# A change to a kernel

A Trainium2 kernel in Tile. Each change is traced through the code before it is run; then its result is given, and at the end why.

## The inputs

From the reference program:

~~~python
kernel_name = 'mk_macaron_d1_jaxref_r8_a7ddfe'
_drawn_inputs = setup_inputs
def setup_inputs(seed: int=0):
    np.random.seed(seed)
    _w = jnp.asarray
    def _L0_attn_setup():
        import jax, jax.numpy as jnp
        import numpy as np
        H = 32
        DN = 128
        DR = 64
        DV = 128
        DQ = DN + DR
        HID = 512
        NEG_INF = -1e+30
        key = jax.random.key(seed)
        k0, k1, k2, k3 = jax.random.split(key, 4)
        B, S = (4, 128)
        hidden_states = jax.random.normal(k0, (B, S, HID), dtype=jnp.float32)
        wq = jax.random.normal(k1, (HID, H * DQ), dtype=jnp.float32) * 0.02
        wkv = jax.random.normal(k2, (HID, H * (DN + DV) + DR), dtype=jnp.float32) * 0.02
        wo = jax.random.normal(k3, (H * DV, HID), dtype=jnp.float32) * 0.02
        return {'hidden_states': hidden_states, 'wq': wq, 'wkv': wkv, 'wo': wo}
    _L0_attn_in = _L0_attn_setup()
    def _L0_ffn_setup():
        import jax, jax.numpy as jnp
        import numpy as np
        BATCH, SEQ, D = (2, 256, 512)
        K, TOPK, RANK = (64, 16, 16)
        ALPHA = 32.0
        SCALING = ALPHA / RANK
        key = jax.random.key(seed)
        k1, k2, k3, k4 = jax.random.split(key, 4)
        x = jax.random.normal(k1, (BATCH, SEQ, D), dtype=jnp.float32)
        A = jax.random.normal(k2, (K, RANK, D), dtype=jnp.float32) * 0.02
        B = jax.random.normal(k3, (K, D, RANK), dtype=jnp.float32) * 0.02
        Wr = jax.random.normal(k4, (K, D), dtype=jnp.float32) * 0.02
        return {'x': x, 'A': A, 'B': B, 'Wr': Wr}
    _L0_ffn_in = _L0_ffn_setup()
    _d = {'L0_attn_hidden_states': _L0_attn_in['hidden_states'], 'L0_attn_wq': _L0_attn_in['wq'], 'L0_attn_wkv': _L0_attn_in['wkv'], 'L0_attn_wo': _L0_attn_in['wo'], 'L0_ffn_A': _L0_ffn_in['A'], 'L0_ffn_B': _L0_ffn_in['B'], 'L0_ffn_Wr': _L0_ffn_in['Wr']}
    _x0 = _d['L0_attn_hidden_states']
    _d['L0_attn_hidden_states'] = jax.random.normal(jax.random.fold_in(jax.random.key(seed), 1), (4, 256, 512), dtype=_x0.dtype)
    del _x0
    return _d
def setup_inputs(seed=0):
    import zlib
    import numpy as np
    out = dict(_drawn_inputs(seed))
    spreads = {}
    factors = {'L0_attn_wq': 4.189, 'L0_ffn_A': 2.73, 'L0_ffn_Wr': 2.896}
    for name, (base, spread) in spreads.items():
        noise = np.random.default_rng([zlib.crc32(name.encode()), seed]).standard_normal(out[name].shape)
        drawn = base * np.exp(spread * noise) if base else spread * noise
        out[name] = jnp.asarray(drawn.astype(out[name].dtype))
    for name, factor in factors.items():
        out[name] = (out[name] * factor).astype(out[name].dtype)
    return out
~~~

## The kernel

This version passes the check below. Parts that the changes do not touch are left out, as marked.

~~~python
import heapq
from contextlib import ExitStack
import concourse.bass as bass
import concourse.tile as tile
from concourse import mybir
from concourse._compat import with_exitstack
from concourse.masks import make_identity
F32 = mybir.dt.float32
AF = mybir.ActivationFunctionType
ALU = mybir.AluOpType
AX = mybir.AxisListType
P = 128
B, S, D = 4, 256, 512
N = B * S
NT = N // P
DC = D // P
H, DN, DR, DV = 32, 128, 64, 128
DQ = DN + DR
HG = 2
NG = H // HG
E, R = 64, 16
KR = E * R
KC = KR // P
SCALE = DQ ** -0.5
EPS = 1e-5
MASKED = -1e30
TAKEN = -3e38
# ... lines 28 to 39 left out
):
    nc = tc.nc
    const = ctx.enter_context(tc.tile_pool(name="const", bufs=1))
    small = ctx.enter_context(tc.tile_pool(name="small", bufs=4))
    scratch = ctx.enter_context(
        tc.tile_pool(name="scratch", bufs=1, space=bass.MemoryType.DRAM)
    )
    turning = ctx.enter_context(
        tc.tile_pool(name="turning", bufs=3, space=bass.MemoryType.DRAM)
    )
    xscope = ctx.enter_context(ExitStack())
    xpool = xscope.enter_context(tc.tile_pool(name="xop", bufs=1))
    vpool = xscope.enter_context(tc.tile_pool(name="wv", bufs=1))
    ps_mm = ctx.enter_context(tc.tile_pool(name="ps_mm", bufs=5, space=bass.MemoryType.PSUM))
    ps_s = ctx.enter_context(tc.tile_pool(name="ps_s", bufs=1, space=bass.MemoryType.PSUM))
    ps_t = ctx.enter_context(tc.tile_pool(name="ps_t", bufs=2, space=bass.MemoryType.PSUM))
    x = const.tile([P, NT, D], F32, tag="x", name="x")
    def load_x(ts):
        for t in ts:
            nc.sync.dma_start(x[:, t, :], x_in[t * P : (t + 1) * P, :])
    load_x((0, 1))
    wr_sb = const.tile([P, DC, E], F32, tag="wr", name="wr_sb")
    nc.sync.dma_start(wr_sb, wr_t.rearrange("(c p) e -> p c e", p=P))
    ident = const.tile([P, P], F32, tag="ident", name="ident")
    make_identity(nc, ident)
    eps = const.tile([P, 1], F32, tag="eps", name="eps")
    nc.gpsimd.memset(eps, EPS)
    warm = const.tile([P, 1], F32, tag="warm", name="warm")
    nc.scalar.activation(warm, eps, AF.Sqrt)
    zeros = const.tile([P, P], F32, tag="zeros", name="zeros")
    nc.vector.memset(zeros, 0.0)
    idle = ps_s.tile([P, 512], F32, tag="s", name="idle")
    for _ in range(14):
        nc.tensor.matmul(idle[:, 0:P], lhsT=zeros, rhs=zeros, start=True, stop=True)
    def norm_stats(ts, name):
        n = len(ts)
        mv = small.tile([P, n, 2], F32, tag="mv", name=f"mv_{name}")
        for j, t in enumerate(ts):
            st = small.tile([P, nc.vector.BN_STATS_DIM], F32, tag="st", name=f"st_{name}_{t}")
            tc.keep_in_program_order(nc.vector.bn_stats(out=st, in_=x[:, t, :]))
            nc.vector.bn_aggr(out=mv[:, j, :], in_=st)
        std = small.tile([P, n], F32, tag="std", name=f"std_{name}")
        nc.scalar.activation(std, mv[:, :, 1], AF.Sqrt, bias=eps)
        minus = small.tile([P, n], F32, tag="minus", name=f"minus_{name}")
        nc.scalar.mul(minus, mv[:, :, 0], -1.0)
        rstd = small.tile([P, n], F32, tag="rstd", name=f"rstd_{name}")
        nc.vector.reciprocal(rstd, std)
        bias = small.tile([P, n], F32, tag="bias", name=f"bias_{name}")
# ... lines 88 to 90 left out
    def normed(pool, ts, name, made=None):
        made = made or [pool.tile([P, D], F32, tag="xn", name=f"xn_{name}_{t}") for t in ts]
        for t, xn, (rstd, bias) in zip(ts, made, norm_stats(ts, f"{name}_{ts[0]}")):
            nc.scalar.activation(xn, x[:, t, :], AF.Identity, bias=bias, scale=rstd)
        return made
    def turned_x(xn, name):
        pt = ps_t.tile([P, DC, P], F32, tag="pt", name=f"ptx_{name}")
        for c in range(DC):
            nc.tensor.transpose(pt[:, c, :], xn[:, c * P : (c + 1) * P], ident)
        return pt
    STEPS = (
# ... lines 102 to 109 left out
    STEPS_LATE = (
# ... lines 111 to 118 left out
    READS = (
        (0, 0, 0), (1, 1, 0), (0, 1, 0), (0, 1, 1), (1, 1, 1), (0, 0, 1), (1, 0, 0), (1, 1, 2)
    )
    LAST = (3, 4, 5, 6)
# ... lines 123 to 137 left out
    def right_sums(eng, t, b11, b12, b21, b22, late=None, pinned=False):
        right, pieces = right_pieces(t, b11, b12, b21, b22)
        late = late or eng
        for piece, on in zip(pieces, (eng, eng, late, late)):
            made = piece(on)
            if pinned:
                tc.keep_in_program_order(made)
                pinned = False
        return right
    def right_pieces(t, b11, b12, b21, b22):
        sums = ((b12, b12, b11), (t[0], b22, b12), (t[1], t[0], b11), (t[2], b21, t[0]))
        pieces = [lambda eng, of=of: eng.tensor_tensor(*of, ALU.subtract) for of in sums]
        return (
            {"M1": b11, "M2": b21, "M3": b22, "M4": t[2], "M5": b12, "M6": t[0], "M7": t[1]},
            pieces,
        )
    def seven(product, read, name, steps=STEPS):
        banks = {}
        for m, b, first, reads in steps:
            if first:
                banks[b] = ps_mm.tile([P, 512], F32, tag="mm", name=f"{name}_{b}")
            product(m, banks[b], first)
            for r in reads:
                read(r, banks[b])
            yield
    def take(steps, n):
        for _ in range(n):
            next(steps, None)
    A_AT = {"M5": 0, "M6": 1, "M7": 2, "M4": 3}
    A_GIVEN = {"M1": (0, 0), "M2": (1, 0), "M3": (1, 1)}
    kept_a = scratch.tile([P, 4, 2, 512], F32, tag="kept_a", name="kept_a")
    kept_b = scratch.tile([P, 4, 4, 256], F32, tag="kept_b", name="kept_b")
    a_v = a_t.rearrange("(c p) k -> p c k", p=P)
    b_v = b_t.rearrange("(c p) d -> p c d", p=P)
    def a_block(k, n):
        return slice(2 * k, 2 * k + 2), slice(512 * n, 512 * n + 512)
    def b_block(k, n):
        return slice(4 * k, 4 * k + 4), slice(256 * n, 256 * n + 256)
    def load_experts(scope, name, side, eng, between):
        pool = scope.enter_context(
            tc.tile_pool(name=f"{name}_w", bufs=1, side=side, reuse_waits="tile")
        )
        b_sb = pool.tile([P, KC, D], F32, tag="b", name=f"b_{name}")
        bt = pool.tile([P, 3, 4, 256], F32, tag="bt", name=f"bt_{name}")
        a_sb = pool.tile([P, DC, KR], F32, tag="a", name=f"a_{name}")
        at = pool.tile([P, 3, 2, 512], F32, tag="at", name=f"at_{name}")
# ... lines 184 to 195 left out
        def keep():
            nc.sync.dma_start(kept_a[:, 0], a_of[1])
            nc.sync.dma_start(kept_a[:, 1:4].rearrange("p t c k -> p (t c k)"), at.rearrange("p t c k -> p (t c k)"))
            nc.sync.dma_start(kept_b[:, 0], b_of[1])
            nc.sync.dma_start(kept_b[:, 1:4].rearrange("p t c d -> p (t c d)"), bt.rearrange("p t c d -> p (t c d)"))
# ... lines 201 to 205 left out
    def load_kept(pool, of, m):
        kept, view, block, shape = (
            (kept_a, a_v, a_block, [P, 2, 512]) if of == "a" else (kept_b, b_v, b_block, [P, 4, 256])
        )
        to = pool.tile(shape, F32, tag=f"{of}_{m}", name=f"{of}_f2_{m}", bufs=1)
        if m in A_GIVEN:
            c, e = block(*A_GIVEN[m])
            nc.sync.dma_start(to, view[:, c, e])
        else:
            nc.sync.dma_start(to, kept[:, A_AT[m]])
        return to
    def ffn(name, pairs, a_sums, b_sums, after, late, aside=None):
        with ExitStack() as scope:
            work = scope.enter_context(
                tc.tile_pool(name=f"{name}_work", bufs=2, side="right", reuse_waits="tile")
            )
            def gates(n, ps):
                sc = work.tile([P, E], F32, tag="sc", name=f"sc_{n}")
                nc.vector.tensor_copy(sc, ps[:, 0:E])
                top = work.tile([P, 8], F32, tag="top", name=f"top_{n}")
                nc.vector.max(out=top, in_=sc)
                left = work.tile([P, E], F32, tag="left", name=f"left_{n}")
# ... lines 228 to 230 left out
                top2 = work.tile([P, 8], F32, tag="top2", name=f"top2_{n}")
                nc.vector.max(out=top2, in_=left)
                left2 = work.tile([P, E], F32, tag="left2", name=f"left2_{n}")
# ... lines 234 to 236 left out
                nmax = work.tile([P, 1], F32, tag="nmax", name=f"nmax_{n}")
# ... lines 238 to 240 left out
                gate = work.tile([P, E], F32, tag="gate", name=f"gate_{n}", bufs=4)
                den = work.tile([P, 1], F32, tag="den", name=f"den_{n}")
# ... lines 243 to 245 left out
                rden = work.tile([P, 1], F32, tag="rden", name=f"rden_{n}")
# ... lines 247 to 249 left out
            def prepare(pair):
# ... lines 251 to 253 left out
                xt = work.tile([P, 2, DC, P], F32, tag="fxT", name=f"fxT_{n}")
# ... lines 255 to 257 left out
                xs = work.tile([P, 4, 2, P], F32, tag="fxs", name=f"fxs_{n}")
# ... lines 259 to 270 left out
                for i, t in enumerate(pair):
                    ps = ps_mm.tile([P, 512], F32, tag="mm", name=f"pr_{name}_{t}")
# ... lines 273 to 282 left out
            def hidden(pair, left, hgs):
                n = f"{name}_{pair[0]}"
                hg = hgs[pair] = work.tile([P, 2, KR], F32, tag="hg", name=f"hg_{n}")
                def product(m, ps, first):
                    for c in range(2):
                        nc.tensor.matmul(
                            ps,
                            lhsT=left[m][:, c, :],
                            rhs=a_right[m][:, c, :],
                            start=first and c == 0,
                            stop=c == 1,
                            skip_group_check=True,
                        )
                def read(r, ps):
                    i, j, adds = READS[r]
                    to = hg[:, i, j * 512 : (j + 1) * 512]
                    if adds == 1:
                        nc.vector.tensor_tensor(to, to, ps, ALU.add)
                    elif adds:
                        nc.vector.tensor_copy(to, ps)
                    else:
                        nc.scalar.copy(to, ps)
# ... lines 305 to 308 left out
            def gated(hg, gate, pinned):
                ek = E // 2
                for j in range(2):
                    for i in range(2):
                        to = hg[:, i, j * 512 : (j + 1) * 512].rearrange("p (e r) -> p e r", r=R)
                        of = gate[i][:, j * ek : (j + 1) * ek].unsqueeze(2)
                        made = nc.gpsimd.tensor_tensor(
                            to, to, of.to_broadcast([P, ek, R]), ALU.mult
                        )
                        if pinned:
                            tc.keep_in_program_order(made)
            def turned(pair, hg):
                n = f"{name}_{pair[0]}"
                hgT = work.tile([P, 2, KC, P], F32, tag="hgT", name=f"hgT_{n}")
                hs = work.tile([P, 3, 4, P], F32, tag="hs", name=f"hs_{n}", bufs=1)
                s1, s2, s4 = (hs[:, i] for i in range(3))
                a11, a12, a21, a22 = (hgT[:, i, j : j + 4] for i in range(2) for j in (0, 4))
                for i, j in ((0, 0), (1, 0), (1, 1), (0, 1)):
                    pool, tag = (ps_t, "pt") if i or j else (ps_s, "s")
                    pt = pool.tile([P, 4, P], F32, tag=tag, name=f"pth_{n}_{i}_{j}")
# ... lines 329 to 345 left out
                def product(m, ps, first):
                    for c in range(4):
                        nc.tensor.matmul(
                            ps[:, 0:256],
                            lhsT=left[m][:, c, :],
                            rhs=b_right[m][:, c, :],
                            start=first and c == 0,
                            stop=c == 3,
                            skip_group_check=True,
                        )
                def read(r, ps):
                    i, j, _ = READS[r]
                    to = x[:, pair[i], j * 256 : (j + 1) * 256]
                    nc.vector.tensor_tensor(to, to, ps[:, 0:256], ALU.add)
# ... lines 360 to 416 left out
    OUTER = {"M1": 0, "M2": 1, "M7": 2, "M4": 3, "M5": 4, "M3": 5, "M6": 6}
    INNER = {"M1": 0, "M2": 1, "M7": 2, "M4": 3, "M5": 4, "M6": 5, "M3": 6}
    xop = [xpool.tile([P, 7, S], F32, tag=f"x{o}", name=f"xop_{o}") for o in range(7)]
    early = [xop[o][:, 6] for o in (6, 5)]
    def inner_sums(o, eng, between=None):
        blocks = [xop[o][:, i] for i in range(4)]
        if o < 2:
            blocks[2] = early[o]
        left_sums(
            eng,
            [xop[o][:, i] for i in (4, 5, 6, 2)],
            *blocks,
            pinned=o > 1,
            between=between,
        )
    def last_outer():
        for of, i in ((early[1], 2), (xop[1][:, 3], 3)):
            tc.keep_in_program_order(
                nc.gpsimd.tensor_tensor(xop[5][:, i], of, xop[6][:, i], ALU.subtract)
            )
# ... lines 437 to 467 left out
    def right_sums_of(p):
        tiles = {}
        def load():
            w = tiles["w"] = opool.tile([P, HG, 512], F32, tag="w", name=f"wo_{p}", bufs=1)
            nc.sync.dma_start(w, wo_v[:, p * HG : (p + 1) * HG, :])
        def one(i):
            w = tiles["w"]
            if i == 0:
                tiles["t"] = opool.tile([P, 3, 256], F32, tag="t", name=f"to_{p}", bufs=1)
            t = [tiles["t"][:, k] for k in range(3)]
            b11, b12, b21, b22 = (
                w[:, k, n * 256 : (n + 1) * 256] for k in range(2) for n in range(2)
            )
            to, a, b = ((b12, b12, b11), (t[0], b22, b12), (t[1], t[0], b11), (t[2], b21, t[0]))[i]
            nc.gpsimd.tensor_tensor(to, a, b, ALU.subtract)
        def keep():
            to = kept_right[p // 4][:, p % 4]
            nc.sync.dma_start(to[:, 0], tiles["w"][:, 0, 256:512])
            nc.sync.dma_start(to[:, 1:4], tiles["t"])
        return load, [lambda i=i: one(i) for i in range(4)], keep
    def two_levels(pool, bufs, name, blocks):
        t, right = {}, {}
        at = {"M1": (0, 0), "M5": (0, 1), "M2": (1, 0), "M3": (1, 1)}
        inner = {"M1": 0, "M5": 1, "M2": 2, "M3": 3, "M6": 4, "M7": 5, "M4": 6}
        def made(m):
            t[m] = pool.tile([P, 7, P], F32, tag="w", name=f"{name}_{m}", bufs=bufs)
            right[m] = {n: t[m][:, i] for n, i in inner.items()}
            if m == "M1":
                right["M7"] = right["M1"]
            return t[m]
        def load(m):
            made(m)
            for i, view in enumerate(blocks(*at[m])):
                nc.sync.dma_start(t[m][:, i : i + 3 : 2], view)
        def less(to, a, b):
            return nc.gpsimd.tensor_tensor(to, a, b, ALU.subtract)
        def plain(m):
            return t[m][:, 0:4]
# ... lines 506 to 517 left out
    FIRST_SUMS = ("T", "M1", "M2", "M6o", "M6", "M5", "M3", "M4o")
    weights = {}
    def begin_qk(p):
        weights["qk", p] = two_levels(
            qkpool,
            7,
            f"wqk_{p}",
            lambda k, n: [view[:, 2 * k : 2 * k + 2, p * HG + n, 0:DN] for view in (wq_v, wk_v)],
        )
    def begin_v(k):
        weights["v", k] = two_levels(
            vpool,
            6,
            f"wv_{k}",
            lambda c, n: [wv_v[:, 2 * c : 2 * c + 2, (2 * k + n) * HG + j] for j in range(HG)],
        )
    def load_all(key):
        for m in ("M1", "M5", "M2", "M3"):
            weights[key][1](m)
    def sum_all(key, pinned=False):
        sums = weights[key][2]
        for name in FIRST_SUMS:
            for one in sums[name]:
                made = one()
                if pinned:
                    tc.keep_in_program_order(made)
                    pinned = False
# ... lines 545 to 560 left out
    def right_pool(scope, name):
        return scope.enter_context(
            tc.tile_pool(name=name, bufs=2, side="right", reuse_waits="tile")
        )
# ... lines 565 to 568 left out
    work = right_pool(attention, "work")
    pairs = right_pool(attention, "pairs")
    mask = pairs.tile([P, 3, P], F32, tag="mask", name="mask", bufs=1)
# ... lines 572 to 584 left out
    BLOCK = ((0, 3), (1, 2))
    def chain(*parts):
        for part in parts:
            yield from part
    def make_qk(p):
# ... lines 590 to 592 left out
        dst = qks[p] = pairs.tile([P, 4, 2, 512], F32, tag="qk", name=f"qk_{p}")
        def part(blocks, r):
            i, j, _ = READS[r]
            return dst[:, blocks, j, i * S : (i + 1) * S]
        def stage(ms, read, name):
            def product(n, ps, first):
                for i, m in enumerate(ms):
                    nc.tensor.matmul(
                        ps[:, i * S : (i + 1) * S],
                        lhsT=right[m][n],
                        rhs=xop[OUTER[m]][:, INNER[n]],
                        start=first and i == 0,
                        stop=True,
                        skip_group_check=True,
                    )
            def read_all(r, ps):
                read(r, ps[:, 0 : len(ms) * S].rearrange("p (m s) -> p m s", s=S))
            yield from seven(product, read_all, f"pqk_{p}_{name}")
        one, base = slice(1, 2), slice(3, 4)
        def add(to, of, ps):
            nc.vector.tensor_tensor(to, of, ps, ALU.add)
        def m1(r, ps):
            to = part(base, r)
            if READS[r][2]:
                add(to, to, ps)
            else:
                nc.scalar.copy(to, ps)
        def onto_copy(blocks):
            def read(r, ps):
                to = part(blocks, r)
                add(to, to if READS[r][2] else part(base, r).to_broadcast(to.shape), ps)
            return read
        def onto(blocks):
            def read(r, ps):
                to = part(blocks, r)
                add(to, to, ps if ps.shape == to.shape else ps.to_broadcast(to.shape))
            return read
        def m47(r, ps):
            two = part(slice(2, 3), r)
            if READS[r][2]:
                both = part(slice(1, 3), r)
                add(both, both, ps)
            else:
                add(two, part(base, r), ps[:, 1:2])
                nc.scalar.copy(part(one, r), ps[:, 0:1])
            if r in LAST:
                nc.gpsimd.tensor_tensor(part(one, r), part(one, r), two, ALU.add)
# ... lines 640 to 654 left out
    vbuf = pairs.tile([P, 6, HG, 512], F32, tag="v", name="vbuf", bufs=1)
    def v_of(p, j, t):
        k, n = divmod(p, 2)
        half, t = divmod(t, 4)
        slot = 2 + 2 * (k % 2) + half if n else half
        return vbuf[:, slot, j, t * P : (t + 1) * P]
# ... lines 661 to 666 left out
            def product(n, ps, first):
                for i, m in enumerate(ms):
                    for t in range(2):
                        nc.tensor.matmul(
                            ps[:, i * S + t * P : i * S + (t + 1) * P],
                            lhsT=xop[OUTER[m]][:, INNER[n], t * P : (t + 1) * P],
                            rhs=right[m][n],
                            start=first and i == 0 and t == 0,
                            stop=True,
                            skip_group_check=True,
                        )
            def read_all(r, ps):
                i, j, adds = READS[r]
                def part(slots):
                    return vbuf[:, slots, j, i * S : (i + 1) * S]
                of = ps[:, 0 : len(ms) * S].rearrange("p (m s) -> p m s", s=S)
                read(part, adds, of, r)
# ... lines 684 to 687 left out
        def add(to, of, ps):
            nc.vector.tensor_tensor(to, of, ps, ALU.add)
        def m1(part, adds, ps, r):
            if adds:
                add(part(one), part(one), ps)
            else:
                nc.scalar.copy(part(one), ps)
        def onto_copy(slots):
            def read(part, adds, ps, r):
                to = part(slots)
                add(to, to if adds else part(one).to_broadcast(to.shape), ps)
            return read
        def onto(slots):
            def read(part, adds, ps, r):
                to = part(slots)
                add(to, to, ps if ps.shape == to.shape else ps.to_broadcast(to.shape))
            return read
        def m47(part, adds, ps, r):
            if adds:
                both = part(slice(1, u + 2, u))
                add(both, both, ps)
            else:
                add(part(two), part(one), ps[:, 1:2])
                nc.scalar.copy(part(second), ps[:, 0:1])
            if r in LAST:
                nc.gpsimd.tensor_tensor(part(second), part(second), part(two), ALU.add)
# ... lines 714 to 737 left out
    LEFT_AT = {"M1": 0, "M7": 1, "M2": 2, "M4": 3, "M5": 4, "M6": 5, "M3": 6}
    RIGHT_AT = {"M5": 0, "M6": 1, "M7": 2, "M4": 3}
    GIVEN = {"M1": (0, 0), "M2": (1, 0), "M3": (1, 256)}
    kept_left = [
        scratch.tile([P, 4, 7, 512], F32, tag=f"left_{k}", name=f"left_{k}") for k in range(NG // 4)
    ]
    kept_right = [
        scratch.tile([P, 4, 4, 256], F32, tag=f"right_{k}", name=f"right_{k}") for k in range(NG // 4)
    ]
    def keep_first(p):
        nc.sync.dma_start(kept_left[p // 4][:, p % 4, 0], attns[p][:, 0, 0:512])
    def left_sums_of(p):
        tiles = {}
# ... lines 751 to 753 left out
        def one(i):
            if i == 0:
                tiles["s"] = hold.tile([P, 3, 512], F32, tag="so", name=f"so_{p}", bufs=1)
            s = [tiles["s"][:, k] for k in range(3)]
            o, a, b, op = (
                (s[0], a21, a22, ALU.add),
                (s[1], s[0], a11, ALU.subtract),
                (s[2], a12, s[1], ALU.subtract),
                (a21, a11, a21, ALU.subtract),
            )[i]
            eng.tensor_tensor(o, a, b, op)
        def keep(parts):
            blocks = attns[p].rearrange("p j (h t) -> p (j h) t", h=2)
            for i in parts:
                nc.sync.dma_start(to[:, i], blocks[:, i] if i < 4 else tiles["s"][:, i - 4])
        return [lambda i=i: one(i) for i in range(4)], keep
    def keep_last(p):
        blocks = attns[p].rearrange("p j (h t) -> p (j h) t", h=2)
        nc.sync.dma_start(kept_left[p // 4][:, p % 4, 2:4], blocks[:, 2:4])
    outer = {}
    OUT_ORDER = ("M1", "M2", "M6", "M5", "M3", "M7", "M4")
    IN_ORDER = ("M1", "M2", "M6", "M5", "M7", "M3", "M4")
    stream = {}
    def out_products():
        operands, tiles = {}, {}
        L_AT = {"M1": 0, "M7": 1, "M2": 2, "M4": 3, "M5": 4, "M6": 5, "M3": 6}
        R_AT = {"M1": 0, "M5": 1, "M2": 2, "M3": 3, "M6": 4, "M7": 5, "M4": 6}
        SUMS = (
# ... lines 782 to 790 left out
        def from_dram(k, g):
            m, of = OUT_ORDER[k // 4], k % 4
            of_g = slice(2 * g, 2 * g + 2)
            left = kept_left[of][:, of_g, LEFT_AT[m]]
            if m in GIVEN:
                h, d = GIVEN[m]
                h += 8 * of + 4 * g
                return left, wo_v[:, h : h + 3 : 2, d : d + 256]
            return left, kept_right[of][:, of_g, RIGHT_AT[m]]
        def load_first(g, bufs=7):
            of_l, of_r = from_dram(0, g)
            if g == 0:
                free = [
                    qkpool.tile([P, 7, P], F32, tag="w", name=f"o_first_{i}", bufs=bufs)
# ... lines 805 to 815 left out
        def sums_first(g):
            for side, (to, a, b, op) in SUMS:
                for part in tiles[0, g][2:3] if side else tiles[0, g][0:2]:
                    nc.vector.tensor_tensor(part[:, to], part[:, a], part[:, b], op)
                yield
        def load(k, groups=(0, 1)):
            m, of = OUT_ORDER[k // 4], k % 4
            if 0 in groups:
                pool, n = (outer["pool"], 1) if k > 6 and k % 4 == 3 else (stream["pool"], 3)
                tiles[k] = (
                    pool.tile([P, 2, 7, S], F32, tag="l", name=f"ol_{m}_{of}", bufs=n),
                    pool.tile([P, 2, 7, P], F32, tag="r", name=f"or_{m}_{of}", bufs=n),
# ... lines 828 to 833 left out
        def sums(k, groups=slice(0, 2)):
            for side, (to, a, b, op) in SUMS:
                of = tiles[k][side][:, groups]
                nc.vector.tensor_tensor(of[:, :, to], of[:, :, a], of[:, :, b], op)
                yield
        def operand(k, n, g, t):
            cols = slice(t * P, (t + 1) * P)
            if k == 0:
                parts = tiles[0, g]
                return parts[t][:, L_AT[n]], parts[2][:, R_AT[n]]
            left, right = tiles[k]
            return left[:, g, L_AT[n], cols], right[:, g, R_AT[n]]
        def block(i, j):
            return x[:, 4 * i : 4 * i + 4, j * 256 : (j + 1) * 256]
        def read(m, banks):
            if m == "M1":
                y = outer["pool"].tile([P, 4, 256], F32, tag="u", name="yu", bufs=1)
                outer["u"] = y
            else:
                y = outer["pool"].tile([P, 4, 256], F32, tag="y", name=f"y_{m}", bufs=1)
# ... lines 854 to 862 left out
            def add(to, of, more):
                nc.vector.tensor_tensor(to, of, more, ALU.add)
# ... lines 865 to 876 left out
                yield
            u = outer["u"]
            for to, of in {
                "M1": ((block(0, 0), u),),
                "M2": ((block(0, 0), y),),
                "M6": ((u, y), (block(0, 1), u)),
                "M5": ((block(0, 1), y), (block(1, 1), y)),
                "M3": ((block(0, 1), y),),
                "M7": ((u, y), (block(1, 0), u), (block(1, 1), u)),
                "M4": ((block(1, 0), y),),
            }[m]:
                add(to, to, of)
                yield
        def accumulators(k):
            pools = (ps_t, ps_mm, ps_t, ps_s) if k % 8 else 4 * (ps_mm,)
            tags = {ps_t: "pt", ps_mm: "mm", ps_s: "s"}
            return [
                pool.tile([P, 512], F32, tag=tags[pool], name=f"po_{OUT_ORDER[k // 4]}_{i}")
                for i, pool in enumerate(pools)
            ]
        steps = 4 * len(OUT_ORDER)
        outer["load"] = load
        load_first(0)
        yield
        load_first(1)
        yield
        yield from sums_first(0)
        reading = iter(())
        for k in range(steps):
            for ahead in range(2 + (k > 4), 3 + (k > 3)):
                if 4 < k + ahead < steps:
                    load(k + ahead)
            if k % 4 == 0:
                banks = accumulators(k)
            summing = sums(k + 1, slice(0, 1) if k == 2 else slice(0, 2)) if k + 1 < steps else iter(())
            late = sums_first(1) if k == 0 else sums(3, slice(1, 2)) if k == 3 else iter(())
            for i in range(14):
                g, (n, at) = i // 7, (IN_ORDER[i % 7], i % 7)
                if i > 2 or k > 0:
                    take(late, 2)
                if 2 <= i < 10 and k > 0 or i > 7:
                    take(summing, 1 + (k == 0))
                if i % 2 == 0:
                    take(reading, 1)
                for t in range(2):
                    cols = at % 2 * 256 + t * P
                    lhsT, rhs = operand(k, n, g, t)
                    nc.tensor.matmul(
                        banks[at // 2][:, cols : cols + P],
                        lhsT=lhsT,
                        rhs=rhs,
                        start=k % 4 == 0 and g == 0 and at % 2 == 0 and t == 0,
                        stop=True,
                        skip_group_check=True,
                    )
                yield
            tiles.pop(k, None)
            take(summing, 8)
            if k % 4 == 3:
                take(reading, 100)
                reading = read(OUT_ORDER[k // 4], banks)
        take(reading, 100)
    def probs(h, b, by_dma=True):
        n = f"{h}_{b}"
        p, j = divmod(h, HG)
        half, a = divmod(b, 2)
        qT, kT = (qks[p][:, BLOCK[half][j], i, a * S : (a + 1) * S] for i in range(2))
        ps = ps_s.tile([P, 512], F32, tag="s", name=f"ps_{n}")
        nc.tensor.matmul(ps[:, 0:P], lhsT=qT[:, 0:P], rhs=kT[:, 0:P], start=True, stop=True)
        nc.tensor.matmul(ps[:, P : 3 * P], lhsT=qT[:, P : 2 * P], rhs=kT, start=True, stop=True)
        s = work.tile([P, 3 * P], F32, tag="s", name=f"s_{n}", bufs=3)
        least = small.tile([P, 2], F32, tag="least", name=f"least_{n}")
        den = small.tile([P, 2], F32, tag="aden", name=f"aden_{n}")
        rden = small.tile([P, 2], F32, tag="arden", name=f"arden_{n}")
        parts = (slice(0, P), slice(P, 3 * P))
        for i, cols in enumerate(parts):
            nc.vector.tensor_tensor_reduce(
                out=s[:, cols],
                in0=ps[:, cols],
                in1=mask_f[:, cols],
                scale=-SCALE,
                scalar=-TAKEN,
                op0=ALU.add,
                op1=ALU.min,
                accum_out=least[:, i : i + 1],
            )
        yield
        for i, cols in enumerate(parts):
            nc.scalar.activation(
                s[:, cols],
                s[:, cols],
                AF.Exp,
                bias=least[:, i : i + 1],
                scale=-1.0,
                accum_out=den[:, i : i + 1],
            )
        yield
        nc.vector.reciprocal(rden, den)
        if not by_dma:
            for i, cols in enumerate(parts):
                nc.scalar.mul(s[:, cols], s[:, cols], rden[:, i : i + 1])
            pTs[h, b] = s
            return
        pn = ps_t.tile([P, 4, 3, 32], F32, tag="pt", name=f"pn_{n}")
        for i, cols in enumerate(parts):
            nc.scalar.mul(
                pn[:, :, i : 2 * i + 1, :].rearrange("p k t c -> p t k c"),
                s[:, cols].rearrange("p (t k c) -> p t k c", k=4, c=32),
                rden[:, i : i + 1],
            )
        yield
        nc.vector.transpose(s, pn.rearrange("p k t c -> p (k t c)"))
        moved = turning.tile([P, 4, 96], F32, tag="moved", name=f"moved_{n}")
        for q in range(4):
            nc.sync.dma_start(
                moved[:, q].rearrange("(k r) x -> r k x", r=32),
                s[32 * q : 32 * q + 32].rearrange("r (k x) -> r k x", k=4),
            )
        yield
        pT = pTs[h, b] = work.tile([P, 4, 3, 32], F32, tag="pT", name=f"pT_{n}")
        nc.sync.dma_start(pT.rearrange("p q t c -> p (q t c)"), moved.rearrange("p q x -> p (q x)"))
    pTs = {}
    def turn(h, b):
        s = pTs[h, b]
        pt = ps_t.tile([P, 3, 4, 32], F32, tag="pt", name=f"ptp_{h}_{b}")
        for i in range(3):
            nc.tensor.transpose(
                pt[:, i].rearrange("p q c -> p (q c)"), s[:, i * P : (i + 1) * P], ident
            )
        pT = pTs[h, b] = work.tile([P, 4, 3, 32], F32, tag="pT", name=f"pT_{h}_{b}")
        nc.scalar.copy(pT.rearrange("p q t c -> p t q c"), pt)
    def attend(h, b):
        n = f"{h}_{b}"
        p, j = divmod(h, HG)
        if p not in attns:
            attns[p] = hold.tile([P, HG, N], F32, tag="attn", name=f"attn_{p}")
        of = pTs.pop((h, b)).rearrange("p q t c -> p t q c")
        po = ps_t.tile([P, 512], F32, tag="pt", name=f"pa_{n}")
        nc.tensor.matmul(
            po[:, 0 : 2 * P],
            lhsT=v_of(p, j, 2 * b),
            rhs=of[:, 0:2],
            start=True,
            stop=False,
        )
        nc.tensor.matmul(
            po[:, P : 2 * P],
            lhsT=v_of(p, j, 2 * b + 1),
            rhs=of[:, 2:3],
            start=False,
            stop=True,
        )
        nc.scalar.copy(attns[p][:, j, b * S : (b + 1) * S], po[:, 0:S])
    v_by[0] = v_stages(0)
    begin_qk(0)
    load_all(("qk", 0))
    sum_all(("qk", 0))
    written_out = ExitStack()
    written_out.enter_context(tc.manual_schedule(engines={mybir.EngineType.PE}))
    first_qk = make_qk(0)
    first_v = chain(*(v_by[0][m] for m in ("M1", "M2", "M6", "M4M7")))
    def first_products(n):
        for _ in range(n):
            take(first_v, 1)
            take(first_qk, 1)
    first_products(2)
    take(first_layer, 1)
    first_products(5)
    take(first_layer, 1)
    tc.keep_in_program_order(weights["v", 0][2]["T3"][0]())
    tc.keep_in_program_order(weights["qk", 0][2]["T3"][0]())
    first_products(7)
    inner_sums(6, nc.gpsimd, last_outer)
    inner_sums(2, nc.gpsimd)
    inner_sums(3, nc.gpsimd)
    inner_sums(4, nc.gpsimd)
    inner_sums(5, nc.gpsimd)
    first_products(7)
    EngineType = mybir.EngineType
    ENGINES = {EngineType.PE, EngineType.DVE, EngineType.Activation, EngineType.Pool, EngineType.SP}
    FIRST_UNITS = (
        "gggg",
        "tgggfffbfffffvfvfvfv",
        "tfvfvfvbfvfvfvf",
        "tfvfvbfvfv",
        "tqqvqqbqqvqqq",
        "tqqvqqbqqvqqq",
        "tqqvqqbqqvqqq",
        "tqqvqqbqqvqqq",
    )
    Q_SUMS = {
        0: ("M6o", "M2", "M6"),
        2: ("T3", "M4o"),
        3: ("M5",),
        4: ("M3",),
    }
    Q_NEXT = {7: ("T", "M1")}
    Q_LOADS = {6: ("M1", "M5"), 7: ("M2", "M3")}
    V_LOADS = {3: ("M1", "M5", "M2"), 5: ("M3",)}
    V_SUMS = ({4: ("T",), 5: ("M1", "M2"), 6: ("M6o",), 7: ("M6",)}, {1: ("T3",), 3: ("M4o",), 5: ("M5",), 6: ("M3",)})
    LEFT_SUMS = ({3: (0, 1), 4: (2, 3)}, {4: (0, 1), 5: (2,), 6: (3,)})
    RIGHT_SUMS = ({1: (0, 1, 2, 3)}, {0: (0, 1), 1: (2, 3)})
    LEFT_STORES = (
        {2: (0, 2), 3: (3,), 5: (4, 5), 8: (1, 6)},
        {2: (0, 2), 4: (3,), 8: (4, 5), 9: (1, 6)},
        {2: (0, 2), 4: (3,), 5: (4, 5), 7: (1, 6)},
    )
    def merged(p):
        q = [0.43 * m for m in (1, 2, 2, 1, 1) for _ in range(7)]
        v = [0.89] * 14 if p % 2 else [0.44] * (21 if p < NG - 2 else 14)
        at, out, total = [0, 0.0, 0, 0.0], [], (sum(q), sum(v) * (1 if p < NG - 2 else 1.4))
        while at[0] < len(q) or at[2] < len(v):
            of_v = at[2] < len(v) and (at[0] == len(q) or at[3] / total[1] < at[1] / total[0])
            k, of, i = ("v", v, 2) if of_v else ("q", q, 0)
            cost = of[at[i]]
            out.append((k, cost))
            at[i] += 1
            at[i + 1] += cost
        return out
    units = [(h, b) for h in range(H) for b in range(B)]
    def sums_of(p, unit):
        found = []
        def some(key, names):
            if key in weights:
                for name in names:
                    found.extend(weights[key][2][name])
        if p < NG - 2:
            some(("qk", p + 2), Q_NEXT.get(unit, ()))
        if p > 1:
            some(("v", p // 2 + 1), V_SUMS[p % 2].get(unit, ()))
            some(("qk", p + 1), Q_SUMS.get(unit, ()))
        elif unit == 2:
            some(("qk", 2), ("T3",))
        if p < NG - 1:
            found.extend(lefts[p - 1][0][i] for i in LEFT_SUMS[p % 2].get(unit, ()))
            found.extend(rights[p - 1][1][i] for i in RIGHT_SUMS[p % 2].get(unit, ()))
            if p == NG - 2 and unit == 5:
                found.extend(rights[NG - 2][1])
        elif unit == 4:
            found.extend(rights[NG - 1][1])
        return found
    rights = [right_sums_of(p) for p in range(NG)]
    lefts = {}
    clock, events = [0.0], []
    def later(time, what, *of):
        heapq.heappush(events, (time, len(events) + 1000 * len(order), what, of))
        order.append(None)
    order = []
    def goes_on(time):
        clock[0] += time
        while events and events[0][0] <= clock[0]:
            _, _, what, of = heapq.heappop(events)
            what(*of)
    def turn_at(h, b):
        turn(h, b)
        clock[0] += 0.33
    def attend_at(h, b):
        attend(h, b)
        clock[0] += 0.65
    def classic(number):
        return number < 8 or number >= 8 * NG - 10
    EXP, MUL, TURN, BACK, PRODUCT = 1.9, 3.4, 5.2, 9.0, 14.5
    CLASSIC = 5.6, 6.8
    def written(p, unit, steps, streams, transfers):
        number = 8 * p + unit
        unit_of = units[number]
        t = clock[0]
        made = probs(*unit_of, not classic(number))
        next(made)
        todo = sums_of(p, unit)
        done, n = 0, len(todo)
        later(t + EXP, take, made, 1)
        later(t + MUL, take, made, 1)
        later(t + 2.5, transfers)
        if classic(number):
            later(t + CLASSIC[0], turn_at, *unit_of)
            later(t + CLASSIC[1], attend_at, *unit_of)
        else:
            later(t + TURN, take, made, 1)
            later(t + BACK, take, made, 1)
            later(t + PRODUCT, attend_at, *unit_of)
        if number == 8 * NG - 9:
            for i in range(8):
                later(t + 2.2 + 0.4 * i, take, streams_o, 1)
        goes_on(0.65)
        for i, (k, cost) in enumerate(steps):
            take(streams[k], 1)
            while done < n and (done + 0.5) / n <= (i + 1) / len(steps):
                todo[done]()
                done += 1
            goes_on(cost)
    def last_transfers(unit):
        load = outer["load"]
        if unit == 1:
            load(2)
        elif unit == 2:
            rights[NG - 1][0]()
        elif unit == 3:
            keep_first(NG - 1)
            load(3, (0,))
        elif unit == 4:
            lefts[NG - 2][1]((0, 2, 3))
        elif unit == 5:
            load(3, (1,))
            lefts[NG - 2][1]((1, 4))
        elif unit == 6:
            load(4)
            rights[NG - 1][2]()
        elif unit == 7:
            lefts[NG - 2][1]((5, 6))
    for p in range(NG):
        last = p == NG - 1
        streams = {"q": make_qk(p + 1), "v": make_v(p), "f": first_qk, "g": first_v}
        if p == NG - 2:
            streams_o = out_products()
        if p == 0:
            for unit in range(HG * B):
                made = probs(*units[unit], False)
                for _ in made:
                    pass
                for k in FIRST_UNITS[unit]:
                    if k in "tb":
                        if unit:
                            (turn if k == "t" else attend)(*units[unit - 1])
                    else:
                        take(streams[k], 1)
            for k in "fgqv":
                take(streams[k], 100)
            written_out.close()
            written_out.enter_context(tc.manual_schedule(engines=ENGINES))
            rights[0][0]()
            later(1.0, turn_at, *units[7])
            later(2.2, attend_at, *units[7])
            continue
        if last:
            xscope.close()
            streaming = ExitStack()
            stream["pool"] = streaming.enter_context(
                tc.tile_pool(name="stream", bufs=3, reuse_waits="tile")
            )
            streams["o"] = streams_o
            outer["load"](1)
            parts = [[("o", 0.44)] * n for n in (6, 6, 6, 5, 5, 5, 6, 6)]
        else:
            steps = merged(p)
            share = sum(cost for _, cost in steps) / 8
            parts, t = [[] for _ in range(8)], 0.0
            for step in steps:
                parts[min(7, int((t + 0.5 * step[1]) / share))].append(step)
                t += step[1]
        for unit in range(HG * B):
            if unit == 2:
                lefts[p - 1] = left_sums_of(p - 1)
            def transfers(p=p, unit=unit):
                if p < NG - 2:
                    if unit == min(Q_LOADS):
                        begin_qk(p + 2)
                    for m in Q_LOADS.get(unit, ()):
                        weights["qk", p + 2][1](m)
                k = p // 2 + 1
                if p % 2 == 0 and 2 * k < NG:
                    if unit == min(V_LOADS):
                        begin_v(k)
                        v_by[k] = v_stages(k)
                    for m in V_LOADS.get(unit, ()):
                        weights["v", k][1](m)
                for back in (1, 2):
                    if p - back >= 0 and not (p == NG - 1 and back == 1):
                        stores = LEFT_STORES[2 if p - back == NG - 3 else (p - back + 1) % 2].get(unit + 8 * (back - 1), ())
                        if stores:
                            lefts[p - back][1](stores)
                if p == NG - 1:
                    last_transfers(unit)
                    return
                if unit == (3 if p == NG - 2 else 4 - p % 2):
                    rights[p - 1][2]()
                if unit == (3 if p == NG - 2 else 5):
                    rights[p][0]()
                if p == NG - 2:
                    if unit == 6:
                        take(streams_o, 1)
                    if unit == 7:
                        rights[NG - 2][2]()
                        take(streams_o, 1)
            if p == NG - 1 and unit == 3:
                for one in lefts[p - 1][0]:
                    one()
            written(p, unit, parts[unit], streams, transfers)
        for k in "qv":
            take(streams[k], 100)
    projecting = streams_o
    done = 45
    while events:
        take(projecting, 1)
        goes_on(0.44)
        done += 1
    keep_last(NG - 1)
    lefts[NG - 1] = left_sums_of(NG - 1)
    for one in lefts[NG - 1][0]:
        one()
    written_out.close()
    def store(_, pair):
        yield
        for t in pair:
            for d in (slice(0, 256), slice(256, 512)):
                nc.sync.dma_start(out[t * P : (t + 1) * P, d], x[:, t, d])
    second_layer = None
    for step in range(done, 8 * 7 * 7):
        if step == 55:
            lefts[NG - 1][1]((1, 4, 5, 6))
            attention.close()
            outer["pool"] = right_pool(ctx, "outer")
        if step == 14 * 8:
            f2_weights = right_pool(ctx, "f2_w")
            a_right, b_right = {}, {}
            second_layer = ffn(
                "f2",
                [(t, t + 1) for t in range(0, NT, 2)],
                lambda: a_right,
                lambda: b_right,
                after=store,
                late=False,
            )
        if second_layer and step % 28 == 0 and len(a_right) < 7:
            m = ("M1", "M2", "M6", "M5", "M7", "M3", "M4")[len(a_right)]
            a_right[m] = load_kept(f2_weights, "a", m)
        if step in (8 * 7 * 5 + 36, 8 * 7 * 6 + 20):
            next(second_layer)
        take(projecting, 1)
    take(projecting, 1)
    streaming.close()
    late_weights = ctx.enter_context(tc.tile_pool(name="f2_wb", bufs=1, reuse_waits="tile"))
    for m in ("M1", "M2", "M6", "M5", "M7", "M3", "M4"):
        b_right[m] = load_kept(late_weights, "b", m)
    for _ in second_layer:
        pass
def kernel(
    L0_attn_hidden_states,
    L0_attn_wq,
    L0_attn_wkv,
    L0_attn_wo,
    L0_ffn_A,
    L0_ffn_B,
    L0_ffn_Wr,
):
    import numpy as np
    import concourse.bacc as bacc
    from concourse.bass_utils import run_bass_kernel_spmd
    given = {
        "x": np.asarray(L0_attn_hidden_states).reshape(N, D),
        "wq": np.asarray(L0_attn_wq),
        "wkv": np.asarray(L0_attn_wkv),
        "wo": np.asarray(L0_attn_wo),
        "a_t": np.asarray(L0_ffn_A).reshape(KR, D).T,
        "b_t": np.asarray(L0_ffn_B).transpose(0, 2, 1).reshape(KR, D),
        "wr_t": np.asarray(L0_ffn_Wr).T,
    }
    nc = bacc.Bacc("TRN2", target_bir_lowering=False, num_devices=1)
    arrays, args = {}, []
    for name, a in given.items():
        a = np.ascontiguousarray(a)
        arrays[f"in_{name}"] = a
        args.append(
            nc.dram_tensor(f"in_{name}", a.shape, mybir.dt.from_np(a.dtype), kind="ExternalInput").ap()
        )
    args.append(nc.dram_tensor("out_x", (N, D), F32, kind="ExternalOutput").ap())
    with tile.TileContext(nc) as tc:
        macaron_kernel(tc, *args)
    r = run_bass_kernel_spmd(nc, [arrays], core_ids=[0])
    return r.results[0]["out_x"].reshape(B, S, D)
~~~

## The check

Each version is built for the chip and then run in the instruction-level simulator with its race detector on. The run must end, and the outputs must be finite and agree with the reference within bounds. A version can fail by a data race, a semaphore race, a deadlock, NaN or inf, wrong values, a read of memory that it has not written, or a refusal by the build. The simulator fills memory that was never written with NaN and refuses most reads of bytes that still belong to an earlier tile. Tile gives a tile its slot at its first write; tiles of one tag take their slots in the order in which the code first writes them, while other ready work may be reordered; a deadlock over slots is found when the kernel is built.

## Change 1, to the kernel above

~~~diff
--- before.py
+++ after.py
@@ -1074,12 +1074,12 @@
     Q_LOADS = {6: ("M1", "M5"), 7: ("M2", "M3")}
     V_LOADS = {3: ("M1", "M5", "M2"), 5: ("M3",)}
     V_SUMS = ({4: ("T",), 5: ("M1", "M2"), 6: ("M6o",), 7: ("M6",)}, {1: ("T3",), 3: ("M4o",), 5: ("M5",), 6: ("M3",)})
-    LEFT_SUMS = ({3: (0, 1), 4: (2, 3)}, {4: (0, 1), 5: (2,), 6: (3,)})
+    LEFT_SUMS = ({4: (0, 1), 5: (2, 3)}, {4: (0, 1), 5: (2,), 6: (3,)})
     RIGHT_SUMS = ({1: (0, 1, 2, 3)}, {0: (0, 1), 1: (2, 3)})
     LEFT_STORES = (
-        {2: (0, 2), 3: (3,), 5: (4, 5), 8: (1, 6)},
-        {2: (0, 2), 4: (3,), 8: (4, 5), 9: (1, 6)},
-        {2: (0, 2), 4: (3,), 5: (4, 5), 7: (1, 6)},
+        {4: (0, 2), 5: (3,), 6: (4, 5), 8: (1, 6)},
+        {4: (0, 2), 5: (3,), 8: (4, 5), 9: (1, 6)},
+        {4: (0, 2), 5: (3,), 6: (4, 5), 7: (1, 6)},
     )
     def merged(p):
         q = [0.43 * m for m in (1, 2, 2, 1, 1) for _ in range(7)]
@@ -1135,8 +1135,8 @@
         clock[0] += 0.65
     def classic(number):
         return number < 8 or number >= 8 * NG - 10
-    EXP, MUL, TURN, BACK, PRODUCT = 1.9, 3.4, 5.2, 9.0, 14.5
-    CLASSIC = 5.6, 6.8
+    EXP, MUL, TURN, BACK, PRODUCT = 1.9, 3.4, 5.2, 10.0, 17.5
+    CLASSIC, EARLY = (6.2, 7.4), 14.0
     def written(p, unit, steps, streams, transfers):
         number = 8 * p + unit
         unit_of = units[number]
@@ -1154,7 +1154,7 @@
         else:
             later(t + TURN, take, made, 1)
             later(t + BACK, take, made, 1)
-            later(t + PRODUCT, attend_at, *unit_of)
+            later(t + (PRODUCT if number < 8 * NG - 13 else EARLY), attend_at, *unit_of)
         if number == 8 * NG - 9:
             for i in range(8):
                 later(t + 2.2 + 0.4 * i, take, streams_o, 1)
~~~

### Trace

1. The diff, hunk by hunk.
- `LEFT_SUMS[0]` (even p) moves from units 3, 4 to 4, 5. Touches `so` (hold, bufs=1) and the in-place sum on `attns[p-1]`.
- `LEFT_STORES`: raw parts 0, 2 move to unit 4, part 3 to 5, and (4, 5) to 6 in rows 0 and 2. Touches `kept_left` in DRAM.
- `BACK` 9→10 and `PRODUCT` 14.5→17.5: tag `pT` (work, bufs=2), `moved` (bufs=3), reads of `vbuf`, writes of `attns`.
- `CLASSIC` becomes (6.2, 7.4): tags `s`, `pt`, `pT`.
- `EARLY` = 14.0 for non-classic `number >= 115`.

2. Length of a unit. `q` sums to 0.43·49 = 21.07. `v` is 9.24 for even p (0.44·21), 12.46 for odd p, 6.16 for p=14. One eighth, plus 0.65 for the scores and 0.65 for one attend, gives about 5.1, 5.5 and 4.7. In p=15 a unit is 0.44·(5 or 6) + 0.65 + 0.98, about 3.8 to 4.3.

3. Left sums and parts. Are all attends of p-1 written before the sums? The last, unit 7, comes at its start + 17.5, about 12.4 after p begins, inside unit 2 (10.2 to 15.3). Sums and raw stores start at unit 4. Under the old table the unit-2 store would come at about 10.2 + 2.5 = 12.7, just past that; the new table leaves a whole unit.

4. Order of sums and stores.
- Even p: sums 0, 1 at unit 4 make parts 4, 5, stored at unit 6; sums 2, 3 at unit 5 make parts 6 and 1, stored at index 8, unit 0 of p+1. The row index `(p - back + 1) % 2` stays 0 for that pair.
- Odd p: sums at 4, 5, 6; stores at index 8 and 9.
- p=14, row 2: sums at 4, 5; stores at 6 and 7.
Each store follows its sum in program order. The single `so` slot is next written at unit 4, after units 0 and 1; in p=15 at unit 3, after unit 7 of p=14.

5. Lookup of `attns`. `left_sums_of(p - 1)` is called at unit 2 of p. `attns[p-1]` was made by the first attend of p-1, in its unit 3, so the entry exists. The body's head is left out. `attns[p]` now gets its first write later, after the (1, 6) store of p-2, which is no tighter. The hold pool's `bufs` line is not printed.

6. Is `pT` over-subscribed, with two slots held longer (10.0 to 17.5)? For units 5.1 apart, the second later `pT` is written at 10 + 10.2 = 20.2, after release at 17.5. At 4.7 it is 19.4, still later. `moved` lives from 5.2 to 10, so at most two are live at once.

7. Change to `EARLY` and classic, with t(114)=0 and 4.7 per unit. Writes/attends: 113 at 5.3/12.8; 114 at 10/17.5; 115 at 14.7/18.7; 116 at 19.4/23.4; 117 at 24.1/28.1; 118 turn 25/26.2; 119 turn 29.7/30.9. There are never more than two live. Attend 118 precedes 117, which is harmless because `pTs` is keyed by unit and the columns are disjoint. `made` is advanced at 1.9, 3.4, 5.2 and 10 before the `pop` at 14; a classic unit sets `pTs` at 3.4, before the turn at 6.2.

8. Later reads of `vbuf`. Could the next v be written before a late attend? Even p uses slots 0, 1; odd p uses `2 + 2 * (k % 2) + half`, which alternates. In odd p the new slots 0, 1 are made while attends of even p finish. Unit 5 reads slot 0, j=1, columns 256:512, at about t8 + 2.2; previously it was before t8. Units 6, 7 read slot 1, j=1, at about 7.3 and 12.4.

9. Which v step writes those? Part of the stage body and the entries of `STEPS` are left out. `merged` yields q first, then v step 1 at about t8 + 1.1; v step 2 comes after q fraction passes 1/14, near t8 + 3.9, past the attend of unit 5. The block (1,1) is `READS` 1, 4, 7; a first write there at v step 1 would hit. The printed read pattern has (1,0) read once and (0,0) as read 0. That fits one bank holding M1, then M6, M7, M4, which puts (1,1) at a later product. Not shown outright; margin about 1.5 or more if step 2 or later.

10. Slot 1 is written by `m47` (`part(second)`). `V_SUMS` odd makes `M4o` only at unit 3, which fits that stage being the second one, near t8 + 20, past 12.4. The odd slots of the next parity begin with M1, whose sums are at unit 5 of even p; attends of the odd pair before end in unit 2. No overlap on these figures.

11. Last pair. The sums of `lefts[14]` come at unit 3 of p=15. Attend 117 is at start + 14, about t(120); 119 is at + 7.4, before t(122). `keep_first(15)` reads units 120 and 121: 121's attend is at + 7.4, the store about two units + 2.5, near 10.9.

12. Does the drain overshoot `step == 55`, which makes `outer["pool"]`? Unit 127 ends near t + 4.27. Ticks of 0.44 reach 6.2 on the fifth (6.47, then + 0.33 = 6.80) and 7.4 on the seventh (7.68). `done` = 45 + 7 = 52, below 55. Even two ticks more keep the branch. `accumulators(4)`, which takes both `pt` banks and `s`, starts at step 56, after all attends and `attention.close()`.

13. `pT` in p=15: turn 6.2, attend 7.4, units about 3.2 or more apart, so one is live at a time. Tag `s` (bufs=3) is held for 6.2, at most two live. `pt` holds one `pn` (3.4 to 5.2) beside an attend's `po`, released by the copy right after it.

14. Weighing. No operand, shape or size changes; this is a consistent retiming whose tables moved together. No fault is found in the printed code. The riskiest access is the late `lhsT=v_of(p, j, 2 * b)` of unit 5 against the next pair's first writes of slot 0; `merged` places v step 2 after it, though the step table is unseen. If wrong, stale order would give wrong values. The forecast is a pass.

Verdict before the run: it passes the check (chance of passing: 81 in 100).

### Result

The version passed the check.

## Why change 1 passed

A near version deadlocked:

~~~text
DeadlockException: Deadlock detected!
Tile pT_29_2_8502 (needed by I-8503, InstTensorCopy from kernel.py::1007) is waiting for a slot of tag 'pT' of pool 'work' (bufs=2); all of that tag's slots are held by pT_29_0_8443, pT_29_1_8493.
If the tiles on a line above must be live at the same time, raise bufs= for their tag or give some of them another tag.
  line 1343, in kernel: with tile.TileContext(nc) as tc:
~~~

From that version to this one:

~~~diff
--- before.py
+++ after.py
@@ -1137,5 +1137,5 @@
         return number < 8 or number >= 8 * NG - 10
     EXP, MUL, TURN, BACK, PRODUCT = 1.9, 3.4, 5.2, 10.0, 17.5
-    CLASSIC = 6.2, 7.4
+    CLASSIC, EARLY = (6.2, 7.4), 14.0
     def written(p, unit, steps, streams, transfers):
         number = 8 * p + unit
@@ -1155,5 +1155,5 @@
             later(t + TURN, take, made, 1)
             later(t + BACK, take, made, 1)
-            later(t + PRODUCT, attend_at, *unit_of)
+            later(t + (PRODUCT if number < 8 * NG - 13 else EARLY), attend_at, *unit_of)
         if number == 8 * NG - 9:
             for i in range(8):
~~~

The place most likely to break is the handover from DMA-turned to classic units, at tag `pT` with `bufs=2`. Unit 118 (`29*4+2`) is the first late classic one, since `8 * NG - 10` is 118.

Take the p=14 unit as about 4.7 and t(114)=0. Unit 116 starts at 9.4, unit 117 at 14.1, unit 118 at 18.8. The `pT` of 117 is first written at 24.1. Unit 118's turn writes a third `pT` at 18.8+6.2=25.0, and its attend is written at 26.2.

With every DMA-turned attend at 17.5, unit 116's attend is written only at 26.9. Both slots are then held by 116 and 117, as the message says: `pT_29_2_8502` waits on `pT_29_0_8443` and `pT_29_1_8493`. The order is fixed by `manual_schedule(engines=ENGINES)`. Likely cycle: on PE the attend of 118 stands ahead of the attend of 116. It needs the copy that waits for the slot that 116's attend frees.

`EARLY` = 14.0 for 115 to 117 writes 116's attend at 23.4, before 25.0. The deciding rule, a slot freed by an instruction queued behind one that needs its waiter, comes from the code and the message.

On a chip. No chip run of this version is shown, and a pass in the simulator leaves that open.

The trace in hindsight. Step 7 decided it: it wrote out 116 at 19.4/23.4, 117 at 24.1/28.1 and 118 at 25/26.2, and found two live `pT` tiles; these recount correctly. Step 14 named the late `vbuf` read riskiest, while the near run shows the `pT` handover. Steps 9 and 10 rest on left-out lines, the step table and parts of the stage bodies, and partly on a guess about banks. Steps 3, 4 and 5 lean on left-out heads of the left sums. The passing run settles the doubt over `vbuf` for this schedule only.

To carry over. When issue times in a hand-fixed schedule are lengthened, list each tile's first write and last read across the switch between two unit kinds, and check that fewer than `bufs` tiles are live before a later unit's writer.
